# A change to a kernel

A Trainium2 kernel in raw Bass. Each change is traced through the code before it is run; then its result is given, and at the end why.

## The inputs

The reference program's inputs, by name, type and shape:

~~~text
x: float32 [2048, 256]
adj: float32 [2048, 2048]
L0_gnn_W: float32 [256, 256]
L0_gnn_attn_l: float32 [256, 1]
L0_gnn_attn_r: float32 [256, 1]
L1_gnn_W1: float32 [256, 64]
L1_gnn_W2: float32 [64, 64]
L1_gnn_W3: float32 [256, 64]
L1_gnn_U1: float32 [2, 256, 256]
L1_gnn_U2: float32 [2, 256, 256]
L1_gnn_U3: float32 [2, 256, 256]
L1_gnn_gamma: float32 [256]
L1_gnn_beta: float32 [256]
~~~

## The kernel

This version passes the check below. Parts that the changes do not touch are left out, as marked.

~~~python
import concourse.bass as bass
import concourse.mybir as mybir
from concourse.alu_op_type import AluOpType as ALU
N = 2048
D = 256
DA = 64
P = 128
NT = N // P
KD = D // P
BANK = 512
NQ = N // BANK
ALPHA = 0.2
EPS_ATT = 1e-9
EPS_LN = 1e-5
P_NUC = 0.9
LOG2_RANGE = 15.0
STEPS = 20
RATIO = [2.0 ** (LOG2_RANGE / 2 ** (k + 1)) for k in range(STEPS)]
LOW_END = (1 - P_NUC) / N * (1 - 1e-5)
COARSE = (5, 8)
FINE = (9, 12)
LIFTS = (2, 4)
MARGIN = 1 + 1e-6
SLOTS = 4
SEG = 64
NSEG = N // SEG
NC = 8 * NSEG
SIDE_FIRST = (4, 3)
FIRST_BETWEEN = ((1, 1, 3, 0), (0, 0, 0, 3))
EARLY = (4, 1)
LIFTS_BEFORE = ({"mix": 1, "spread": 1, "use_mix": 1, "use_spread": 1}, {"mix": 1, "second": 4})
PLACES = ((3, 3, 16), (0, 0, 8))
CHECK_EARLY = 2
H2_FIRST = 6
OUT_PARTS = ((0, NT // 2 - 1), (NT // 2 - 1, NT - 2), (NT - 2, NT))
def staggered(items):
    tasks = []
    for i in range(len(items) + 2):
        for lag, what in enumerate(("", "turn_", "use_")):
            if 0 <= i - lag < len(items):
                kind, t = items[i - lag]
                tasks.append((what + kind, t))
    return tasks
def order_of_step(step):
    side = [("spread" if step == 0 else "second", t) for t in range(NT)]
    first, side = side[:SIDE_FIRST[step]], side[SIDE_FIRST[step]:]
    first = staggered(first) if step == 0 else first
    tasks = []
    if step == 0:
        tasks += [("xt", q) for q in range(6)] + [("gk", 0), ("gk", 1), ("xt", 6), ("xt", 7), ("gk", 2), ("gk", 3)]
    for t, n in zip(range(SLOTS), FIRST_BETWEEN[step]):
        tasks += [("logits", t)] + first[:n]
        first = first[n:]
    tasks += first
    for a in range(0, NT, 2):
        logits = [("logits", t + SLOTS) for t in (a, a + 1) if t + SLOTS < NT]
        mixes = [("mix", a), ("mix", a + 1)]
        now, side = side[:2], side[2:]
        for logit in logits[:1]:
            tasks.insert(len(tasks) - EARLY[step], logit)
        tasks += [("flip", a), ("flip", a + 1)] + logits[1:]
        if step == 0:
            if a == NT - 2:
                tasks += mixes + [("turn_" + k, t) for k, t in mixes] + [("next_gk", NQ - 1)]
                tasks += [("use_" + k, t) for k, t in mixes]
            else:
                tasks += staggered(mixes + now)
            if a == NT - 4:
                tasks += [("next_gk", q) for q in range(NQ - 1)]
        else:
            tasks += mixes[:1] + now[:1] + mixes[1:] + now[1:]
    assert not side
    return tasks
ORDER = [order_of_step(0), order_of_step(1)]
def scalar_order(step):
    tasks, lifts = [], []
    order = list(ORDER[step])
    for t in range(0, NT - SLOTS, 2):
        order.remove(("logits", t + SLOTS))
        order.insert(order.index(("flip", t)) + 1, ("logits", t + SLOTS))
    for kind, t in order:
        if kind in LIFTS_BEFORE[step]:
            for _ in range(LIFTS_BEFORE[step][kind]):
                if lifts:
                    tasks.append(lifts.pop(0))
                    if lifts and lifts[0][0] == "steer":
                        tasks.append(lifts.pop(0))
        if kind == "flip" and t % 2 == 0:
            tasks += lifts
            lifts = []
        tasks.append((kind, t))
        if kind == "logits" and t % 2 and t > 1:
            q = t // 2
            tasks.append(("lift_from", q))
# ... lines 95 to 97 left out
def coarse_units(q, coarse, first):
    units = [("begin", q)]
    for k in range(first, coarse):
        units += [("probe", 2 * q, k), ("probe", 2 * q + 1, k)]
        units += [("compare", q, k), ("factor", q, k), ("move", q, k)]
    return units
def search_units(step):
    coarse, lifts = COARSE[step], LIFTS[step]
    pairs = NT // 2
    units = [("max", 0), ("max", 1)]
    ahead = coarse_units(0, coarse, 0)
    units += ahead[:6] + [("max", 2)] + ahead[6:11] + [("max", 3)] + ahead[11:]
    for q in range(pairs):
        units += [("collect", 2 * q), ("collect", 2 * q + 1), ("resolve", q)]
        for k in range(coarse, FINE[step]):
            units += [("fine", 2 * q, k), ("fine", 2 * q + 1, k), ("compare", q, k), ("factor", q, k), ("move", q, k)]
        units += [("finish", q)]
        ahead = coarse_units(q + 1, coarse, lifts) if q + 1 < pairs else []
        more = q + 2 < pairs
        before, check, after = PLACES[step]
        units += ahead[:before] + [("max", 2 * q + 4)] * more + ahead[before:check]
        units += [("check", q), ("keep", q)] + ahead[check:after] + [("max", 2 * q + 5)] * more + ahead[after:]
    return units
class Tally:
    def __init__(self, sem):
        self.sem, self.n = sem, 0
    def on(self, ins, by=1):
        self.n += by
        ins.then_inc(self.sem, by)
        return self.n
def build(nc, x, adj, W, attn_l, attn_r, W1, W2, W3, U1, U2, U3, gamma, beta, out):
    from contextlib import ExitStack
    f32 = mybir.dt.float32
    ACT = mybir.ActivationFunctionType
    AX = mybir.AxisListType.X
    adjT_dram = nc.dram_tensor("adjT_scratch", [NT, P, NT * P], f32, kind="Internal").ap()
    x1_dram = nc.dram_tensor("x1_scratch", [P, NT * D], f32, kind="Internal").ap()
    rows = lambda ap: ap.rearrange("(t p) d -> p t d", p=P)
    with ExitStack() as ctx:
        def sb(name, shape):
            return ctx.enter_context(nc.sbuf_tensor(name, shape, f32))
        def sem(name):
            return ctx.enter_context(nc.semaphore(name))
# ... lines 141 to 143 left out
        XT = sb("XT", [P, KD, N])
# ... lines 145 to 186 left out
        lost_any = ctx.enter_context(nc.sbuf_tensor("lost_any", [P, NT], mybir.dt.int32))
        arena = sb("arena", [P, 33792])
        at = [0]
        def view(words):
            v = arena[:, at[0]:at[0] + words]
            at[0] += words
            return v
# ... lines 194 to 210 left out
        lifted = ctx.enter_context(nc.sbuf_tensor("lifted", [P, 4 * D], f32))
# ... lines 212 to 216 left out
        V = view(NT * 2 * D).rearrange("p (t d) -> p t d", t=NT)
        V3 = view(NT * D).rearrange("p (t d) -> p t d", t=NT)
        GT = view(N)
        KT = view(N // 2)
        E = view(SLOTS * N).rearrange("p (s n) -> p s n", s=SLOTS)
        AT = view(2 * N).rearrange("p (s n) -> p s n", s=2)
        ST = view(2 * N).rearrange("p (s n) -> p s n", s=2)
        nat = view(2 * D).rearrange("p (s n) -> p s n", s=2)
        natT = view(2 * D).rearrange("p (s n) -> p s n", s=2)
        yA = view(2 * 2 * D).rearrange("p (s n) -> p s n", s=2)
        x1r = arena[:, 0:NT * D]
        top8, sum2, sum4 = (st6[:].rearrange("p a b -> p (a b)")[:, 32 * i:32 * i + 32].rearrange("p (s n) -> p s n", s=2)
                            for i in range(3))
        cut = yt
        gam = arena[:, NT * D:NT * D + D]
        bet = arena[:, NT * D + D:NT * D + 2 * D]
        nth, aim, above, signs, rest, nlift0, nlift1, side_of = off1, off2, deno, rden, sm, sm2, rsum, csum
        junk = mbuf[:].bitcast(mybir.dt.uint8).rearrange("p (s n) -> p s n", s=2)
        junk2 = ctx.enter_context(nc.sbuf_tensor("junk2", [P, 2, NC], mybir.dt.uint8))
        Lp = ctx.enter_context(nc.psum_tensor("Lp", [P, NQ, BANK], f32))
        pr = ctx.enter_context(nc.psum_tensor("pr", [P, 2, BANK], f32))
        tr = ctx.enter_context(nc.psum_tensor("tr", [P, 2, BANK], f32))
# ... lines 239 to 242 left out
        adjT_out = [sem(f"adjT_out{i}") for i in range(2)]
        st_in = [sem(f"st_in{i}") for i in range(2)]
        consts_set = sem("consts_set")
        var_set = sem("var_set")
        sqrt_set = sem("sqrt_set")
        norm_set = sem("norm_set")
        h_set = sem("h_set")
        wl_set = sem("wl_set")
        nm_set = sem("nm_set")
        exp_set = sem("exp_set")
        att_set = sem("att_set")
        rsum_set = sem("rsum_set")
        colacc_set = sem("colacc_set")
        adjq_full, adjq_free = sem("adjq_full"), sem("adjq_free")
        attq_full, attq_free = sem("attq_full"), sem("attq_free")
        tr_full, tr_free = sem("tr_full"), sem("tr_free")
        pr_full, pr_free = sem("pr_full"), sem("pr_free")
        l_full, l_free = sem("l_full"), sem("l_free")
        max_set = sem("max_set")
        keep_set = sem("keep_set")
        lift_set = sem("lift_set")
        lost_set, any_set = sem("lost_set"), sem("any_set")
        slow_done = sem("slow_done")
        rz_set = sem("rz_set")
        ym_set, ee_set, x1_set = sem("ym_set"), sem("ee_set"), sem("x1_set")
        y_set = sem("y_set")
        eye_set = sem("eye_set")
        inv_set = sem("inv_set")
        xb_set = sem("xb_set")
        out_set = sem("out_set")
        vec_done, act_done, pool_done = sem("vec_done"), sem("act_done"), sem("pool_done")
        TR_H = 0
        TR_W1 = TR_H + NT // 2
        TR_X = TR_W1 + 1
        PR_WL = 0
        PR_A2 = PR_WL + 1
        PR_W12 = PR_A2 + NQ
        PR_H2 = PR_W12 + 1
        PR_Y = PR_H2 + NT
        PR_CS = PR_Y + NT
        PR_GK = PR_CS + 1
        Y_KINDS = (("use_mix", "use_spread"), ("mix", "second"))
        uses = {"xt": (1, 0, 0), "gk": (0, 2, 0), "next_gk": (0, 2, 0), "logits": (0, 0, 0), "flip": (4, 0, 0), "mix": (0, 1, 0), "turn_mix": (1, 0, 0), "use_mix": (0, 1, 1),
                "spread": (0, 1, 0), "turn_spread": (1, 0, 0), "use_spread": (0, 2, 1), "second": (0, 1, 1)}
        TRU, PRU, YU = {}, {}, {}
        ntr, npr, ny = TR_X, PR_GK, 0
        for step in range(2):
            for kind, t in ORDER[step]:
                key = (step, kind, t)
                TRU[key], PRU[key], YU[key] = ntr, npr, ny
                a, b, c = uses[kind] if (step == 0 or kind != "mix") else (0, 1, 1)
                ntr, npr, ny = ntr + a, npr + b, ny + c
        GK_DONE = [PRU[(0, "gk", NQ - 1)] + 2, PRU[(0, "next_gk", NQ - 1)] + 2]
        LN_PARTS = ((0, NT), (0, NT - 4), (NT - 4, NT), (0, NT - 2), (NT - 2, NT))
        items = [(k, t) for k, t in ORDER[0] if k in ("mix", "spread")]
        y_parts = [(s, k, t) for s in range(2) for k, t in ORDER[s] if k in Y_KINDS[s]]
        panels = [(s, k, t) for s in range(2) for k, t in ORDER[s] if k in ("spread", "second")]
        CHECK_BEFORE, seen = [], 0
        for s in range(2):
            for kind, t in ORDER[s]:
                if kind == "flip" and t % 2 == 0:
                    seen = s * NT // 2 + t // 2 + 1
                    for m in range(max(0, len(CHECK_BEFORE) - CHECK_EARLY), len(CHECK_BEFORE)):
                        CHECK_BEFORE[m] = seen
                if kind in Y_KINDS[s]:
                    CHECK_BEFORE.append(seen)
        block = ctx.enter_context(nc.Block())
        @block.sync
        def _(sp):
            sp.dma_start(We[:, :, 0:D], rows(W)).then_inc(w0_in, 16)
            for i, a in enumerate((attn_l, attn_r)):
                sp.dma_start(albc[:, i, :],
                             a.rearrange("d o -> o d").to_broadcast([P, D])).then_inc(w0_in, 16)
            for i in range(4):
                part = slice(i * NT // 4, (i + 1) * NT // 4)
                sp.dma_start(Xb[:, part, :], rows(x)[:, part, :]).then_inc(x_in[i], 16)
            def load_adj(t):
                if t >= 3:
                    u = t - 2
                    sp.wait_ge(att_set, u)
                    sp.wait_ge(rsum_set, u)
                    sp.wait_ge(colacc_set, u)
                    sp.wait_ge(adjq_full, 4 * u)
                sp.dma_start(adjn[:, t % 3, :], adj[t * P:(t + 1) * P, :]).then_inc(adj_in[t % 3], 16)
            load_adj(0)
            sp.dma_start(W1s[:], rows(W1)).then_inc(w1_in, 16)
            sp.dma_start(W2s[:], W2).then_inc(w1_in, 16)
            for i in range(2):
                sp.dma_start(W3s[:, :, i, :], rows(W3)).then_inc(w1_in, 16)
            for s in range(2):
                sp.dma_start(U12s[:, :, s, 0:D], rows(U1[s])).then_inc(w1_in, 16)
                sp.dma_start(U12s[:, :, s, D:2 * D], rows(U2[s])).then_inc(w1_in, 16)
                sp.dma_start(U3s[:, :, s * D:(s + 1) * D], rows(U3[s])).then_inc(w1_in, 16)
            load_adj(1)
            load_adj(2)
            for t in range(NT):
                sp.wait_ge(eye_set, t + 1)
                sp.dma_start(adjT_dram[t], adjT[:, t % 2, :]).then_inc(adjT_out[t % 2], 16)
                if t + 3 < NT:
                    load_adj(t + 3)
            sp.wait_ge(x1_set, NT)
            sp.dma_start(x1_dram, Xb[:].rearrange("p t d -> p (t d)")).then_inc(x1_out, 16)
            for s in range(2):
                sp.wait_ge(adjT_out[s], 16 * NT // 2)
            sp.wait_ge(h_set, 2 * NT)
            sp.wait_ge(pr_free, PR_CS + 1)
            for n, panel in enumerate(panels):
                if n >= 2:
                    sp.wait_ge(pr_full, PRU[panels[n - 2]] + 1)
                sp.dma_start(ST[:, n % 2, :], adjT_dram[panel[2]]).then_inc(st_in[n % 2], 16)
            sp.wait_ge(pr_full, PRU[panels[-1]] + 1)
            sp.wait_ge(x1_out, 16)
            sp.dma_start(gam, gamma.rearrange("(o d) -> o d", o=1).to_broadcast([P, D])).then_inc(x1_in, 16)
            sp.dma_start(bet, beta.rearrange("(o d) -> o d", o=1).to_broadcast([P, D])).then_inc(x1_in, 16)
            sp.dma_start(x1r, x1_dram).then_inc(x1_in, 16)
            for first, end in OUT_PARTS:
                sp.wait_ge(out_set, end)
                sp.dma_start(rows(out)[:, first:end, :], Xb[:, first:end, :]).then_inc(y_out, 16)
            sp.wait_ge(y_out, 16 * len(OUT_PARTS))
        @block.gpsimd
        def _(pool):
            done = Tally(pool_done)
            n = done.on(nc.gpsimd.memset(ident[:], 0.0))
            nc.gpsimd.memset(ones[:], 1.0).then_inc(consts_set, 1)
            pool.wait_ge(pool_done, n)
            nc.gpsimd.affine_select(out=ident[:], in_=ident[:], compare_op=ALU.not_equal, fill=1.0, base=0,
                                    pattern=[[-1, P]], channel_multiplier=1).then_inc(consts_set, 1)
            for t in range(NT):
                pool.wait_ge(adj_in[t % 3], 16 * (t // 3 + 1))
                if t == 0:
                    nc.gpsimd.tensor_copy(colacc[:], adjn[:, 0, :]).then_inc(colacc_set, 1)
                else:
                    pool.wait_ge(colacc_set, t)
                    nc.gpsimd.tensor_tensor(out=colacc[:], in0=colacc[:], in1=adjn[:, t % 3, :],
                                            op=ALU.add).then_inc(colacc_set, 1)
                pool.wait_ge(adjq_free, 4 * (t + 1))
                own = adjT[:, t % 2, t * P:(t + 1) * P]
                nc.gpsimd.tensor_tensor(out=own, in0=own, in1=ident[:], op=ALU.add).then_inc(eye_set, 1)
            pool.wait_ge(x1_out, 16)
            pool.wait_ge(h_set, 2 * NT)
            n = done.on(nc.gpsimd.tensor_copy(Xb[:], Xn[:]))
            checks = 0
            for m, (s, kind, t) in enumerate(y_parts):
                while checks < CHECK_BEFORE[m]:
                    pool.wait_ge(lost_set, checks + 1)
                    one = slice(checks, checks + 1)
                    nc.gpsimd.partition_all_reduce(lost_any[:, one], lost_pair[:, one], P,
                                                   bass.bass_isa.ReduceOp.max).then_inc(any_set, 1)
                    checks += 1
                    if checks == NT:
                        pool.wait_ge(x1_in, 48)
                        for t in range(NT):
                            nc.gpsimd.tensor_tensor(out=x1r[:, t * D:(t + 1) * D], in0=x1r[:, t * D:(t + 1) * D],
                                                    in1=bet, op=ALU.add).then_inc(xb_set, 1)
                pool.wait_ge(pool_done, n)
                pool.wait_ge(pr_free, PRU[(s, kind, t)] + 1)
                halves = 1 if kind in ("mix", "use_mix") else 2
                for i in range(halves):
                    add = nc.gpsimd.tensor_tensor(out=Xb[:, t, :], in0=Xb[:, t, :],
                                                  in1=yA[:, m % 2, i * D:(i + 1) * D], op=ALU.add)
                    if i < halves - 1:
                        n = done.on(add)
                        pool.wait_ge(pool_done, n)
                add.then_inc(y_set, 1)
                if m + 1 < len(y_parts):
                    pool.wait_ge(y_set, m + 1)
        @block.scalar
        def _(act):
            done = Tally(act_done)
            def copy(out_, in_, scale=1.0):
                return nc.scalar.activation(out_, in_, ACT.Copy, scale=scale)
            def roots(n):
                a, b = LN_PARTS[n]
                act.wait_ge(var_set, n + 1)
                nc.scalar.activation(sd[:, a:b], ve[:, a:b], ACT.Sqrt).then_inc(sqrt_set, 1)
            def normalise(t):
                nc.scalar.activation(Xn[:, t, :], Xb[:, t, :], ACT.Relu, bias=nmr[:, t:t + 1],
                                     scale=rstd[:, t:t + 1]).then_inc(h_set, 1)
            def flipped(n, q):
                act.wait_ge(tr_full, n + 1)
                copy(XT[:, :, q * 2 * P:(q + 1) * 2 * P],
                     tr[:, n % 2, :].rearrange("p (c n) -> p c n", c=KD)).then_inc(tr_free, 1)
            def a2_row(q):
                n = PR_A2 + q
                act.wait_ge(pr_full, n + 1)
                copy(a2bc[:, q * BANK:(q + 1) * BANK], pr[:, n % 2, :]).then_inc(pr_free, 1)
            def h2_rows(t):
                n = PR_H2 + t
                act.wait_ge(pr_full, n + 1)
                copy(h2[:, t, 0:D], pr[:, n % 2, 0:D]).then_inc(pr_free, 1)
            act.wait_ge(consts_set, 2)
            nc.scalar.activation(nmr[:, 0:2], ones[:], ACT.Sqrt)
            act.wait_ge(pr_full, PR_WL + 1)
            copy(wlbc, pr[:, PR_WL % 2, 0:D]).then_inc(pr_free, 1)
            roots(0)
            act.wait_ge(norm_set, 1)
# ... lines 439 to 446 left out
            act.wait_ge(tr_full, TR_W1 + 1)
            copy(W1T, tr[0:DA, TR_W1 % 2, 0:D]).then_inc(tr_free, 1)
            act.wait_ge(pr_full, PR_W12 + 1)
            w12 = pr[:, PR_W12 % 2, 0:KD * DA].rearrange("p (c n) -> p c n", c=KD)
            copy(W12[:, :, 0, :], w12)
            copy(W12[:, :, 1, :], w12).then_inc(pr_free, 1)
            def weights(t):
                if t >= 2:
                    act.wait_ge(attq_full, 4 * (t - 1))
                if t == 0:
                    act.wait_ge(pr_free, PR_A2 + NQ)
                    act.wait_ge(nm_set, 1)
                nc.scalar.activation(att[:, t % 2, :], a2bc[:], ACT.Exp, bias=off1[:, t:t + 1])
                nc.scalar.activation(att2[:, t % 2, :], a2bc[:], ACT.Exp, bias=off2[:, t:t + 1],
                                     scale=ALPHA).then_inc(exp_set, 1)
            def adj_rows(t):
                act.wait_ge(adj_in[t % 3], 16 * (t // 3 + 1))
                if t >= 2:
                    act.wait_ge(rsum_set, t - 1)
                nc.scalar.activation(junk[:, t % 2, :], adjn[:, t % 3, :], ACT.Copy,
                                     accum_out=rsum[:, t:t + 1]).then_inc(rsum_set, 1)
            def elu_exp(t):
                act.wait_ge(ym_set, t + 1)
                nc.scalar.activation(tA[:, t % 2, :], tA[:, t % 2, :], ACT.Exp).then_inc(ee_set, 1)
# ... lines 471 to 501 left out
            for step in range(2):
                moved = 0
                for task in scalar_order(step):
                    kind, t = task[0], task[1]
                    if kind in ("lift_from", "lift", "steer"):
# ... lines 507 to 514 left out
                        if kind == "lift":
                            e = E[:, t % SLOTS, :]
                            act.wait_ge(act_done, max(moved, done.n - 1))
                            done.on(nc.scalar.activation(lifted[:, 0, :], e, ACT.Relu, bias=nth[:, t:t + 1],
                                                         accum_out=above[:, t:t + 1]))
                            act.wait_ge(act_done, max(moved, done.n - 1))
                            done.on(nc.scalar.activation(lifted[:, 1, :], e, ACT.Sign, bias=nth[:, t:t + 1],
                                                         accum_out=signs[:, t:t + 1]))
# ... lines 523 to 560 left out
                    if kind in ("gk", "next_gk"):
# ... lines 562 to 570 left out
                        part = slice(half * DA, (half + 1) * DA)
                        copy(KT[part, col * BANK:(col + 1) * BANK], pr[part, (v + 1) % 2, :]).then_inc(pr_free, 1)
                    if kind == "logits":
                        if g == 0:
# ... lines 575 to 581 left out
                    if kind == "flip":
                        for q in range(4):
                            act.wait_ge(tr_full, u + q + 1)
                            copy(AT[:, t % 2, q * BANK:(q + 1) * BANK], tr[:, (u + q) % 2, :]).then_inc(tr_free, 1)
                    if kind == "spread" or kind == "mix" and step == 0:
                        k = items.index((kind, t))
                        act.wait_ge(pr_full, v + 1)
                        if kind == "mix":
                            act.wait_ge(rz_set, g // 2 + 1)
                        copy(nat[:, k % 2, :], pr[:, v % 2, 0:D],
                             rz[:, t:t + 1] if kind == "mix" else 1.0).then_inc(pr_free, 1)
                    if kind in ("turn_mix", "turn_spread"):
                        k = items.index((kind[5:], t))
                        act.wait_ge(tr_full, u + 1)
                        where = XT[:, :, t * P:(t + 1) * P] if kind == "turn_mix" else \
                            natT[:, k % 2, :].rearrange("p (c n) -> p c n", c=KD)
                        copy(where, tr[:, u % 2, 0:D].rearrange("p (c n) -> p c n", c=KD)).then_inc(tr_free, 1)
                    if kind in Y_KINDS[step] and m >= 2:
                        act.wait_ge(y_set, m - 1)
                    if kind == "use_mix":
                        act.wait_ge(pr_full, v + 1)
                        copy(yA[:, m % 2, 0:D], pr[:, v % 2, 0:D])
                        copy(V3[:, t, :], pr[:, v % 2, D:2 * D]).then_inc(pr_free, 1)
                    if kind == "mix" and step == 1:
                        if t == NT - 2:
                            roots(3)
                        act.wait_ge(pr_full, v + 1)
                        act.wait_ge(rz_set, g // 2 + 1)
                        nc.scalar.activation(yA[:, m % 2, 0:D], pr[:, v % 2, 0:D], ACT.Copy,
                                             scale=rz[:, t:t + 1]).then_inc(pr_free, 1)
                    if kind == "use_spread":
                        act.wait_ge(pr_full, v + 1)
                        if t == 0:
                            act.wait_ge(inv_set, 1)
                        for s, where in enumerate((yA[:, m % 2, :], V[:, t, :])):
# ... lines 617 to 619 left out
                            copy(where[:, D:2 * D], b[:, D:2 * D], cinv[:, t:t + 1]).then_inc(pr_free, 1)
                    if kind == "second":
                        act.wait_ge(pr_full, v + 1)
                        b = pr[:, v % 2, :]
# ... lines 624 to 628 left out
        def _(pe):
            pe.wait_ge(consts_set, 2)
            def ring(free, n, depth=2):
                if n >= depth:
                    pe.wait_ge(free, n - depth + 1)
            def flip_rows(base, h_base, q):
                n = base + q
                pe.wait_ge(h_set, h_base + 2 * q + 2)
                ring(tr_free, n)
                for i in range(2):
                    for c in range(KD):
                        last = nc.tensor.transpose(tr[:, n % 2, (2 * c + i) * P:(2 * c + i + 1) * P],
                                                   Xn[:, 2 * q + i, c * P:(c + 1) * P], ident[:])
                last.then_inc(tr_full, 1)
            def a2_row(q):
                n = PR_A2 + q
                pe.wait_ge(wl_set, 2)
                pe.wait_ge(tr_free, TR_H + 2 * q + 2)
                ring(pr_free, n)
                for c in range(KD):
                    last = nc.tensor.matmul(pr[:, n % 2, :], wrb[:, c, :], XT[:, c, q * BANK:(q + 1) * BANK],
                                            start=c == 0, stop=c == KD - 1)
                last.then_inc(pr_full, 1)
            pe.wait_ge(wl_set, 1)
            for c in range(KD):
                last = nc.tensor.matmul(pr[:, PR_WL % 2, c * P:(c + 1) * P], wlb[:, c, :], ident[:],
# ... lines 655 to 661 left out
            a2_row(3)
            pe.wait_ge(w1_in, 16 * 10)
            ring(tr_free, TR_W1)
            for c in range(KD):
                last = nc.tensor.transpose(tr[0:DA, TR_W1 % 2, c * P:(c + 1) * P], W1s[:, c, :], ident[:])
            last.then_inc(tr_full, 1)
            pe.wait_ge(tr_free, TR_W1 + 1)
            ring(pr_free, PR_W12)
            for c in range(KD):
# ... lines 671 to 680 left out
            def adj_flip(t, q):
                n = 4 * t + q
                if n < 2:
                    pe.wait_ge(tr_free, TR_W1 + 1)
                pe.wait_ge(adj_in[t % 3], 16 * (t // 3 + 1))
                ring(adjq_free, n)
                for i in range(4):
                    j = (4 * q + i) * P
                    last = nc.tensor.transpose(tr[:, n % 2, i * P:(i + 1) * P], adjn[:, t % 3, j:j + P], ident[:])
                last.then_inc(adjq_full, 1)
            def att_flips(t):
                pe.wait_ge(att_set, t + 1)
                for q in range(4):
                    n = 4 * t + q
                    ring(attq_free, n, 4)
                    for i in range(4):
                        j = (4 * q + i) * P
                        last = nc.tensor.transpose(Lp[:, q, i * P:(i + 1) * P], att[:, t % 2, j:j + P], ident[:])
                    last.then_inc(attq_full, 1)
            def product(n, panel, right, width):
                ring(pr_free, n)
                for j in range(NT):
                    last = nc.tensor.matmul(pr[:, n % 2, 0:width], panel[:, j * P:(j + 1) * P], right[:, j, 0:width],
                                            start=j == 0, stop=j == NT - 1)
                last.then_inc(pr_full, 1)
            for q in range(4):
                adj_flip(0, q)
            att_flips(0)
            for t in range(NT):
                if 0 < t < NT - 1:
                    att_flips(t + 1)
                n = PR_Y + t
                pe.wait_ge(attq_free, 4 * (t + 1))
                if t == 0:
                    pe.wait_ge(pr_free, PR_Y)
                ring(pr_free, n)
                for j in range(NT):
                    if t + 1 < NT and j % 4 == 2:
                        adj_flip(t + 1, j // 4)
                    last = nc.tensor.matmul(pr[:, n % 2, 0:D], attT[:, t % 2, j * P:(j + 1) * P], h2[:, j, 0:D],
                                            start=j == 0, stop=j == NT - 1)
                last.then_inc(pr_full, 1)
                if t == 0:
                    att_flips(1)
            pe.wait_ge(adjq_free, 4 * NT)
            pe.wait_ge(colacc_set, NT)
            ring(pr_free, PR_CS)
            for j in range(NT):
                last = nc.tensor.matmul(pr[:, PR_CS % 2, j:j + 1], colacc[:, j * P:(j + 1) * P], ones[:, 0:1],
                                        start=True, stop=True)
            last.then_inc(pr_full, 1)
            np_ = [0]
            for step in range(2):
                for kind, t in ORDER[step]:
                    key = (step, kind, t)
                    u, v = TRU[key], PRU[key]
                    g = step * NT + t
                    if kind == "xt":
                        flip_rows(u - t, NT, t)
                    if kind in ("gk", "next_gk"):
                        pe.wait_ge(tr_free, TRU[(0, "xt", 2 * t + 1)] + 1 if kind == "gk" else TRU[(0, "turn_mix", 4 * t + 3)] + 1)
                        for i, w in enumerate((W12, W3s)):
                            ring(pr_free, v + i)
                            for c in range(KD):
                                last = nc.tensor.matmul(pr[:, (v + i) % 2, :], w[:, c, :, :].rearrange("p a b -> p (a b)"),
                                                        XT[:, c, t * BANK:(t + 1) * BANK],
                                                        start=c == 0, stop=c == KD - 1)
                            last.then_inc(pr_full, 1)
                    if kind == "logits":
                        if g:
                            pe.wait_ge(l_free, g)
                        if t == 0:
                            pe.wait_ge(pr_free, GK_DONE[step])
                        for q in (0, 2, 1, 3):
                            part = slice(q // 2 * DA, (q // 2 + 1) * DA)
                            last = nc.tensor.matmul(Lp[:, q, :], GT[part, t * P:(t + 1) * P],
                                                    KT[part, q % 2 * BANK:(q % 2 + 1) * BANK],
                                                    start=True, stop=True)
                        last.then_inc(l_full, 1)
                    if kind == "flip":
                        pe.wait_ge(keep_set, g + 1)
                        for q in range(4):
                            ring(tr_free, u + q)
                            for i in range(4):
                                j = (4 * q + i) * P
                                last = nc.tensor.transpose(tr[:, (u + q) % 2, i * P:(i + 1) * P],
                                                           E[:, t % SLOTS, j:j + P], ident[:])
                            last.then_inc(tr_full, 1)
                    if kind == "mix":
                        pe.wait_ge(tr_free, TRU[(step, "flip", t)] + 4)
                        product(v, AT[:, t % 2, :], V3 if step else Xn, D)
                    if kind == "spread":
                        pe.wait_ge(st_in[np_[0] % 2], 16 * (np_[0] // 2 + 1))
                        product(v, ST[:, np_[0] % 2, :], Xn, D)
                        np_[0] += 1
                    if kind == "second":
                        pe.wait_ge(pr_free, PRU[(0, "use_spread", NT - 1)] + 2)
                        pe.wait_ge(st_in[np_[0] % 2], 16 * (np_[0] // 2 + 1))
                        product(v, ST[:, np_[0] % 2, :], V, 2 * D)
                        np_[0] += 1
                    if kind in ("turn_mix", "turn_spread"):
                        product_key = (0, kind[5:], t)
                        k = items.index(product_key[1:])
                        pe.wait_ge(pr_free, PRU[product_key] + 1)
                        ring(tr_free, u)
                        for c in range(KD):
                            last = nc.tensor.transpose(tr[:, u % 2, c * P:(c + 1) * P], nat[:, k % 2, c * P:(c + 1) * P],
                                                       ident[:])
                        last.then_inc(tr_full, 1)
                    if kind in ("use_mix", "use_spread"):
                        turn = "turn_" + kind[4:]
                        k = items.index((kind[4:], t))
                        pe.wait_ge(tr_free, TRU[(0, turn, t)] + 1)
                        for s in range(1 if kind == "use_mix" else 2):
                            ring(pr_free, v + s)
                            for c in range(KD):
                                if kind == "use_mix":
                                    left, right = XT[:, c, t * P:(t + 1) * P], U3s[:, c, :]
                                else:
                                    left, right = natT[:, k % 2, c * P:(c + 1) * P], U12s[:, c, s, :]
                                last = nc.tensor.matmul(pr[:, (v + s) % 2, :], left, right,
# ... lines 802 to 804 left out
        def _(dve):
            done = Tally(vec_done)
            def link(ins):
                done.on(ins)
                dve.wait_ge(vec_done, done.n)
            def stats(tiles, ready=None):
                for t in tiles:
                    if ready:
                        ready(t)
                    n = done.on(nc.vector.bn_stats(st6[:, t, :], Xb[:, t, :]))
                    if t > tiles[0]:
                        dve.wait_ge(vec_done, n - 1)
                        n = done.on(nc.vector.bn_aggr(mv[:, t - 1, :], st6[:, t - 1, :]))
                dve.wait_ge(vec_done, done.n)
                link(nc.vector.bn_aggr(mv[:, tiles[-1], :], st6[:, tiles[-1], :]))
            def scales(n, shift=True):
                a, b = LN_PARTS[n]
                part = slice(a, b)
                nc.vector.tensor_scalar(out=ve[:, part], in0=mv[:, part, 1], scalar1=EPS_LN, scalar2=None,
                                        op0=ALU.add).then_inc(var_set, 1)
                dve.wait_ge(sqrt_set, n + 1)
                link(nc.vector.reciprocal(y0[:, part], sd[:, part]))
                link(nc.vector.tensor_tensor(out=yt[:, part], in0=y0[:, part], in1=y0[:, part], op=ALU.mult))
                link(nc.vector.tensor_tensor(out=yt[:, part], in0=yt[:, part], in1=ve[:, part], op=ALU.mult))
                link(nc.vector.tensor_scalar(out=yt[:, part], in0=yt[:, part], scalar1=-0.5, scalar2=1.5,
                                             op0=ALU.mult, op1=ALU.add))
                link(nc.vector.tensor_tensor(out=rstd[:, part], in0=y0[:, part], in1=yt[:, part], op=ALU.mult))
                if shift:
                    nc.vector.scalar_tensor_tensor(out=nmr[:, part], in0=mv[:, part, 0], scalar=-1.0,
                                                   in1=rstd[:, part], op0=ALU.mult, op1=ALU.mult).then_inc(norm_set, 1)
            dve.wait_ge(w0_in, 48)
            for i in range(2):
# ... lines 837 to 858 left out
            link(nc.vector.reduce_max(a2max[:], a2bc[:], axis=AX))
            link(nc.vector.tensor_scalar(out=sm[:], in0=h2[:, :, D], scalar1=a2max[:], scalar2=None, op0=ALU.add))
            link(nc.vector.tensor_scalar(out=sm2[:], in0=sm[:], scalar1=ALPHA, scalar2=None, op0=ALU.mult))
            link(nc.vector.tensor_tensor(out=sm[:], in0=sm[:], in1=sm2[:], op=ALU.max))
            done.on(nc.vector.tensor_tensor(out=off1[:], in0=h2[:, :, D], in1=sm[:], op=ALU.subtract))
            nc.vector.scalar_tensor_tensor(out=off2[:], in0=h2[:, :, D], scalar=ALPHA, in1=sm[:], op0=ALU.mult,
                                           op1=ALU.subtract).then_inc(nm_set, 1)
            def elu_parts(t):
                n = PR_Y + t
                dve.wait_ge(pr_full, n + 1)
                if t >= 2:
                    dve.wait_ge(ee_set, t - 1)
                nc.vector.tensor_scalar(out=tA[:, t % 2, :], in0=pr[:, n % 2, 0:D], scalar1=rden[:, t:t + 1],
                                        scalar2=0.0, op0=ALU.mult, op1=ALU.min).then_inc(ym_set, 1)
                nc.vector.tensor_scalar(out=tB[:, t % 2, :], in0=pr[:, n % 2, 0:D], scalar1=rden[:, t:t + 1],
                                        scalar2=0.0, op0=ALU.mult, op1=ALU.max).then_inc(pr_free, 1)
            def residual(t):
                dve.wait_ge(ee_set, t + 1)
                dve.wait_ge(pr_free, PR_Y + t + 1)
                link(nc.vector.scalar_tensor_tensor(out=tB[:, t % 2, :], in0=tA[:, t % 2, :], scalar=-1.0,
                                                    in1=tB[:, t % 2, :], op0=ALU.add, op1=ALU.add))
                nc.vector.tensor_tensor(out=Xb[:, t, :], in0=Xb[:, t, :], in1=tB[:, t % 2, :],
                                        op=ALU.add).then_inc(x1_set, 1)
                dve.wait_ge(x1_set, t + 1)
                stats(range(t, t + 1))
            for t in range(NT + 3):
                if t < NT:
                    a = att[:, t % 2, :]
                    dve.wait_ge(exp_set, t + 1)
                    dve.wait_ge(adj_in[t % 3], 16 * (t // 3 + 1))
                    link(nc.vector.tensor_tensor(out=a, in0=a, in1=att2[:, t % 2, :], op=ALU.max))
                    nc.vector.scalar_tensor_tensor(out=a, in0=a, scalar=1.0, in1=adjn[:, t % 3, :], op0=ALU.mult,
                                                   op1=ALU.mult, accum_out=deno[:, t:t + 1]).then_inc(att_set, 1)
                    dve.wait_ge(att_set, t + 1)
                    link(nc.vector.tensor_scalar(out=rden[:, t:t + 1], in0=deno[:, t:t + 1], scalar1=EPS_ATT,
                                                 scalar2=None, op0=ALU.add))
                    done.on(nc.vector.reciprocal(rden[:, t:t + 1], rden[:, t:t + 1]))
                    for q in range(4):
# ... lines 897 to 920 left out
            def bisect(i, first, unread, rows_of):
                two = slice(2 * i, 2 * i + 2)
                with dve.Fori(first, STEPS, 1) as k:
# ... lines 924 to 932 left out
                    nc.vector.tensor_scalar(out=fs[:, two], in0=cs[:, two], scalar1=ups[:, bass.ds(k, 1)],
                                            scalar2=downs[:, bass.ds(k, 1)], op0=ALU.mult,
                                            op1=ALU.add).then_inc(slow_done, 1)
                    dve.wait_ge(slow_done, 4)
                    nc.vector.tensor_tensor(out=th[:, two], in0=th[:, two], in1=fs[:, two],
                                            op=ALU.mult).then_inc(slow_done, 1)
                    dve.wait_ge(slow_done, 5)
            def take(i, flags):
                two = slice(2 * i, 2 * i + 2)
                dve.sem_clear(slow_done)
                nc.vector.tensor_scalar(out=fs[:, two], in0=flags[:, two], scalar1=0.0, scalar2=None,
                                        op0=ALU.is_equal).then_inc(slow_done, 1)
                dve.wait_ge(slow_done, 1)
                nc.vector.tensor_tensor(out=cut[:, two], in0=cut[:, two], in1=fs[:, two],
                                        op=ALU.mult).then_inc(slow_done, 1)
                dve.wait_ge(slow_done, 2)
                nc.vector.tensor_tensor(out=cut[:, two], in0=cut[:, two], in1=th[:, two],
                                        op=ALU.max).then_inc(slow_done, 1)
                dve.wait_ge(slow_done, 3)
            def whole_rows(i):
                two = slice(2 * i, 2 * i + 2)
                dve.sem_clear(slow_done)
                nc.vector.tensor_scalar(out=Ts[:, two], in0=Zs[:, two], scalar1=P_NUC, scalar2=None,
                                        op0=ALU.mult).then_inc(slow_done, 1)
                nc.vector.tensor_scalar(out=th[:, two], in0=Zs[:, two], scalar1=LOW_END * RATIO[0], scalar2=None,
                                        op0=ALU.mult).then_inc(slow_done, 1)
                dve.wait_ge(slow_done, 2)
                bisect(i, 0, lambda t: junk[:, t % 2, :], lambda t: E[:, t % SLOTS, :])
                take(i, lost)
# ... lines 962 to 964 left out
            for step in range(2):
                coarse = COARSE[step]
                probed, compared, factored, moved = {}, {}, {}, {}
                for unit in search_units(step):
# ... lines 969 to 985 left out
                    if kind == "probe":
                        e = E[:, i % SLOTS, :]
                        dve.wait_ge(vec_done, max(moved[i // 2], junk_free[i % 2]))
                        probed[i // 2] = junk_free[i % 2] = done.on(nc.vector.scalar_tensor_tensor(
                            out=junk[:, i % 2, :], in0=e, scalar=th[:, i:i + 1], in1=e, op0=ALU.is_gt, op1=ALU.mult,
                            accum_out=Ms[:, i:i + 1]))
                    if kind == "fine":
                        c = cand[:, i % 2, :]
                        dve.wait_ge(vec_done, max(moved[i // 2], junk2_free[i % 2]))
                        probed[i // 2] = junk2_free[i % 2] = done.on(nc.vector.scalar_tensor_tensor(
                            out=junk2[:, i % 2, :], in0=c, scalar=th[:, i:i + 1], in1=c, op0=ALU.is_gt, op1=ALU.mult,
# ... lines 997 to 1013 left out
                    if kind == "collect":
# ... lines 1015 to 1021 left out
                        for half in range(2):
                            e = E[:, i % SLOTS, half * N // 2:(half + 1) * N // 2]
                            dve.wait_ge(vec_done, max(junk_free))
                            masked = done.on(nc.vector.scalar_tensor_tensor(
                                out=mbuf[:], in0=e, scalar=hi[:, i:i + 1], in1=e, op0=ALU.is_le, op1=ALU.mult,
# ... lines 1027 to 1046 left out
                    if kind == "finish":
# ... lines 1048 to 1088 left out
                        for t in (2 * i, 2 * i + 1):
                            c = cand[:, t % 2, :]
                            junk2_free[t % 2] = done.on(nc.vector.scalar_tensor_tensor(
                                out=junk2[:, t % 2, :], in0=c, scalar=cut[:, t:t + 1], in1=c, op0=ALU.is_ge,
                                op1=ALU.mult, accum_out=Ms[:, t:t + 1]))
                        dve.wait_ge(vec_done, max(junk2_free))
                        link(nc.vector.scalar_tensor_tensor(out=eighth[:, two], in0=Ms[:, two], scalar=MARGIN,
                                                            in1=Ts[:, two], op0=ALU.mult, op1=ALU.is_lt))
# ... lines 1097 to 1099 left out
                    if kind == "check":
# ... lines 1101 to 1103 left out
                        with dve.If(any_lost > 0):
                            dve.wait_ge(vec_done, max(cut_set, *junk2_free))
                            bisect(i, FINE[step], lambda t: junk2[:, t % 2, :], lambda t: cand[:, t % 2, :])
                            take(i, eighth)
                            with dve.If(any_lost > 1):
                                dve.wait_ge(vec_done, max(junk_free))
                                whole_rows(i)
                    if kind == "keep":
# ... lines 1112 to 1118 left out
            def finished(n):
                a, b = LN_PARTS[n]
                stats(range(a, b), lambda t: dve.wait_ge(y_set, YU[(1, "mix", t)] + 1))
                scales(n, shift=False)
                dve.wait_ge(x1_in, 48)
                for t in range(a, b + 1):
# ... lines 1125 to 1128 left out
                    if t > a:
                        dve.wait_ge(xb_set, t)
                        dve.wait_ge(vec_done, n - (t < b))
                        nc.vector.scalar_tensor_tensor(
                            out=Xb[:, t - 1, :], in0=Xb[:, t - 1, :], scalar=rstd[:, t - 1:t],
                            in1=x1r[:, (t - 1) * D:t * D], op0=ALU.mult, op1=ALU.add).then_inc(out_set, 1)
            finished(3)
            finished(4)
_INS = ["x", "adj", "L0_gnn_W", "L0_gnn_attn_l", "L0_gnn_attn_r", "L1_gnn_W1", "L1_gnn_W2", "L1_gnn_W3",
        "L1_gnn_U1", "L1_gnn_U2", "L1_gnn_U3", "L1_gnn_gamma", "L1_gnn_beta"]
def kernel(**inputs):
# ... lines 1140 to 1144 left out
    for name in _INS:
        a = np.ascontiguousarray(inputs[name])
        arrays[f"in_{name}"] = a
        args.append(nc.dram_tensor(f"in_{name}", a.shape, mybir.dt.from_np(a.dtype), kind="ExternalInput").ap())
    out = nc.dram_tensor("out", (N, D), mybir.dt.float32, kind="ExternalOutput").ap()
# ... lines 1150 to 1153 left out
~~~

## The check

Each version is built for the chip and then run in the instruction-level simulator with its race detector on. The run must end, and the outputs must be finite and agree with the reference within bounds. A version can fail by a data race, a semaphore race, a deadlock, NaN or inf, wrong values, a read of memory that it has not written, or a refusal by the build. The simulator fills memory that was never written with NaN and refuses most reads of bytes that still belong to an earlier tile. The race detector takes semaphore waits and drains, with what follows from them, as order. Queue order serves between TensorE's matmuls and transposes, except in the row-tile case below; on another engine it does not order a compute instruction's write after an earlier compute instruction's read, whatever the distance. It also counts as data races, when nothing orders them, two engines on one PSUM bank and 32-partition quadrant, reads included; two matmuls from different row tiles of one tiling mode into one bank and quadrant; and two Pool instructions in which different Q7 cores both read or both write the same 16 partitions, the cores being counted from each operand's start partition. A wait on an engine's compute instruction covers its earlier compute instructions. Most reads of SBUF or PSUM bytes last written under another tensor's name are refused, padding included.

## Change 1, to the kernel above

~~~diff
--- before.py
+++ after.py
@@ -25,10 +25,10 @@
 SEG = 64
 NSEG = N // SEG
 NC = 8 * NSEG
-SIDE_FIRST = (4, 3)
-FIRST_BETWEEN = ((1, 1, 3, 0), (0, 0, 0, 3))
-EARLY = (4, 1)
-LIFTS_BEFORE = ({"mix": 1, "spread": 1, "use_mix": 1, "use_spread": 1}, {"mix": 1, "second": 4})
+SIDE_FIRST = (4, 4)
+FIRST_BETWEEN = ((1, 1, 3, 0), (0, 0, 0, 4))
+EARLY = (2, 1)
+LIFTS_BEFORE = ({"mix": 1, "spread": 1, "use_mix": 1, "use_spread": 1}, {"mix": 1, "second": 3})
 PLACES = ((3, 3, 16), (0, 0, 8))
 CHECK_EARLY = 2
 H2_FIRST = 6
~~~

### Trace

1. Diff, one hunk.
 - `SIDE_FIRST[1]` 3→4: one more "second" ahead of step 1's main loop.
 - `FIRST_BETWEEN[1]` last entry 3→4: all four follow logits 3.
 - `EARLY[0]` 4→2: place of early logits in step 0's PE list.
 - `LIFTS_BEFORE[1]["second"]` 4→3: ScalarE lift placement.
 - Derived: `PRU`, `YU`, `panels`, `y_parts`, `CHECK_BEFORE`. No shape or allocation.

2. Does `assert not side` hold? Step 1: 16-4=12 left, two per trip, a=0..10 empties it. At a=12 and 14 `now` is empty and `mixes[:1] + now[:1] + ...` gives two mixes. Each "second" appears once; s15 moves from a=12 to a=10.

3. EARLY[0], first trip. The tail after logits 3 is use0, spread3, turn2, use1, turn3, use2, use3. Logits 4 was before use1 and is now before use2. `uses["logits"]` is (0,0,0), so no ring number moves. `scalar_order` removes ("logits", 4) and reinserts it after flip 0, so ScalarE's step 0 order is unchanged.

4. Can later logits starve DVE? Step 0 places (3,3,16) put begin(1), two probes and max 4 before check 0 and keep 0, and PE's flip 0 waits `keep_set`. PE logits 4 still precedes flip 0. PE now does use1 and turn3 first. turn3 needs ScalarE's spread3 copy, which precedes ScalarE's turn3 and needs nothing from max 4. use1's `ring(pr_free)` needs copies up to use0/spread3, whose y waits concern m<2. No cycle.

5. Middle trip, a=4: the staggered tail is use_mix5, turn_spread, use_spread, use_spread; logits 10 now goes before the last two. use_mix5 on ScalarE waits for part m-2, the last use_spread of the group before, gated by check 3. That check needs finish(2), already passed since flip 4 ran. Max 10 follows finish(3), which needs no logits 10. Last trip a=10 inserts logits 14 likewise; next_gk starts at a=12, after logits 15 on PE. Open path.

6. Step 1 PE head: l0..l3, s0, s1, s2, l4, s3, flip0. Could s2 block l4 and so max 4? s2's ring needs ScalarE's s0 copy, preceded by lifts of pair 1 only. Places (0,0,8) put max 4 before check and begin(1) after keep, so these come behind max 4 on DVE, but s0's copy and pair 1's lifts do not depend on it. The lift's source lines are partly left out, but fewer lifts now stand before s0.

7. Checks. Step 1 parts begin at m=32: s0 and s1 need 8, s2 and s3 need 9 (flip 0 raises the last two). ScalarE's s2 waits for s0, s3 for s1, both gated by 8. mix0 waits for s2, gated by 9, which needs only finish(0) of step 1. Middle group: mix10 and s14 need 14, mix11 and s15 need 15.

8. End: before flip 14 the last two parts are now mix12 and mix13, gated by 16 (formerly s15 and mix13). Pool then does check 16 and waits `x1_in` 48. Sync issues those loads after `pr_full` of `panels[-1]`=s15, which PE passed at a=10. `x1r` overlays V; only "second" products read V, and the last is covered by that wait. mix14 waits for mix12's add; mix13 for s15. `roots(3)` at mix14 needs rows 0..13 added, mix13 being the last; ScalarE has copied it. No cycle.

9. Lifts, step 1: `LIFTS` 4 suggests 8 lifts per pair (lines 95 to 97 left out). Pair 1: three before s0, three before s1, two before s2. Later pairs: 1+3+1+3=8, all before the next even flip; otherwise `tasks += lifts` flushes the rest. Pair 7, from logits 15, finishes before flip 12. Are E reads ordered before overwrite? Logits 6 on ScalarE follows flip 2, whose `tr_full` follows `keep_set`, behind DVE's use of the lift results. The alternating `lifted` halves keep `act_done` waits of done.n-1, independent of neighbours.

10. Buffers after reordering. yA: part m is written after `y_set` m-1, so part m-2 is consumed. ST: the load for panel n waits for `pr_full` of n-2, recomputed from `PRU`. pr: `ring` plus recomputed numbers. Does row t receive anything after mix t? Second t precedes mix t throughout (s4 follows mix0, s15 precedes mix12), so `YU[(1,"mix",t)]+1` covers all adds.

11. Weighing: counts derive from `ORDER` on every engine, and neither a cycle nor an unordered access appeared. The riskiest move is s15 earlier with check 16 and the x1r overlay ahead of mix12; `sp.wait_ge(pr_full, PRU[panels[-1]] + 1)` closes it. Remaining doubt lies in left-out lift lines. A pass is expected.

Verdict before the run: it passes the check (chance of passing: 90 in 100).

### Result

The version deadlocked.

~~~text
DeadlockException: Deadlock detected!
simulate(): machine quiescent with 17 timeline(s) still parked — deadlock:
  core 0 I-12199: parked on SemWait { wait: SyncWait { sync_type: semaphore, id: 147, ant_name: Some("y_set"), wait_mode: sem_ge_imm, wait_value: Some(61), wait_reg: None }, receive_overhead_ns: 7 }
  core 0 I-12316: parked on SemWait { wait: SyncWait { sync_type: semaphore, id: 97, ant_name: Some("barrier_Pool_Activation_PE_DVE_SP_release"), wait_mode: sem_ge_imm, wait_value: Some(1), wait_reg: None }, receive_overhead_ns: 12 }
  core 0 I-243: parked on SemWait { wait: SyncWait { sync_type: semaphore, id: 151, ant_name: Some("out_set"), wait_mode: sem_ge_imm, wait_value: Some(7), wait_reg: None }, receive_overhead_ns: 0 }
  core 0 I-3030: parked on SemWait { wait: SyncWait { sync_type: semaphore, id: 147, ant_name: Some("y_set"), wait_mode: sem_ge_imm, wait_value: Some(61), wait_reg: None }, receive_overhead_ns: 4 }
[cut]
~~~

## Trying a fix

The message, cut after four waits, shows two on `y_set` 61: ScalarE before mix14 (part m=62, m-1=61) and DVE in `finished(3)` for row 12 (`YU` 60, plus 1). Sync waits for `out_set` 7. Both lack Pool's part 60, mix12. The change moves s15 to part 59, so `CHECK_BEFORE` first reaches 16 at mix12, formerly at s15. There Pool runs the `bet` additions, whose `for t in range(NT)` overwrites the outer `t` with 15. Pool then waits for `PRU[(1, "mix", 15)] + 1`, a copy ScalarE makes only after mix14. With s15 the overwrite was harmless. The repair must preserve the part's `t`; renaming the inner index does so and keeps the new order. Restoring `SIDE_FIRST` would only hide it. No other printed loop shows this slip.

~~~diff
--- before.py
+++ after.py
@@ -392,6 +392,6 @@
                     if checks == NT:
                         pool.wait_ge(x1_in, 48)
-                        for t in range(NT):
-                            nc.gpsimd.tensor_tensor(out=x1r[:, t * D:(t + 1) * D], in0=x1r[:, t * D:(t + 1) * D],
+                        for j in range(NT):
+                            nc.gpsimd.tensor_tensor(out=x1r[:, j * D:(j + 1) * D], in0=x1r[:, j * D:(j + 1) * D],
                                                     in1=bet, op=ALU.add).then_inc(xb_set, 1)
                 pool.wait_ge(pool_done, n)
~~~

Pool now waits for mix12's own `pr_free` count, already reached, and adds to row 12; that raises `y_set` to 61 and frees ScalarE and DVE. Part 61 then gives DVE row 13 and `roots(3)` its input. The 16 `xb_set` increments and their slices stay the same, and no memory or semaphore is added. The remaining risk is a race in the reordered lifts or left-out lines that the deadlock hid, which looks small. Chance of passing: 91 in 100.

The patched version passed the check.

The pass confirms that the overwritten `t` was the only fault this check meets: with the inner index renamed, all parts complete; the patched version was not run on a chip. The patch cures the fault at its source. It adds no wait and keeps every line of the change. The forecast's race in the lifts or left-out lines did not appear.

## Why change 1 failed

The deciding rule comes from the code and from Python: an inner `for` rebinds the outer loop's name, and the wait built afterwards uses the new value. These waits form a cycle, so a chip would hang too; the Trainium skill's page on debugging hangs lists unsatisfiable waits as a cause. Before the change the loop ran at part 60, s15, whose own `t` was already 15.

The trace in hindsight. Step 8 went wrong. It found that "the last two parts are now mix12 and mix13, gated by 16 (formerly s15 and mix13)" and that "Pool then does check 16", the exact trip that fails. It then closed with "No cycle" without carrying `t` through the lines that follow the check, `PRU[(s, kind, t)]` and `Xb[:, t, :]`. Its own "mix14 waits for mix12's add" was the other half of the cycle.

Step 11's claim that "counts derive from `ORDER` on every engine" hides the same slip: after the inner loop, Pool looks up its count under another part's key. It named s15 earlier with check 16 as the riskiest move, but looked only at the `x1r` overlay. Its remaining doubt, the left-out lift lines, was misplaced: the patched version passes with them untouched. The part indices and check counts in steps 7 and 8 recount correctly.

To carry over. When a reordering changes which loop trip runs a conditional block, execute that block and the lines after it with the new trip's Python variables. An inner loop that reuses the outer variable can be harmless only because the old trip's value equalled its last one.
